# A change to a kernel

A Trainium2 kernel in raw Bass. Each change is traced through the code before it is run; then its result is given, and at the end why.

## The inputs

The reference program's inputs, by name, type and shape:

~~~text
L0_attn_x: float32 [2, 1024, 256]
L0_attn_slope_rate: float32 [16, 1, 1]
L0_attn_W_qkvu: float32 [1024, 256]
L0_attn_W_out: float32 [256, 256]
L0_ffn_wg: float32 [8, 256]
L0_ffn_sh_gate: float32 [512, 256]
L0_ffn_sh_up: float32 [512, 256]
L0_ffn_sh_down: float32 [256, 512]
L0_ffn_ex_gate: float32 [8, 512, 256]
L0_ffn_ex_up: float32 [8, 512, 256]
L0_ffn_ex_down: float32 [8, 256, 512]
L0_c: float32 [2, 256]
L0_wmod: float32 [256, 1536]
~~~

## The kernel

This version passes the check below. Parts that the changes do not touch are left out, as marked.

~~~python
import numpy as np
from contextlib import ExitStack
import concourse.bass as bass
from concourse import mybir
P = 128
B, S, D = 2, 1024, 256
KD = D // P
NH, DH = 16, 16
HP = P // DH
NT = B * S // P
NC = S // P
NE, FF, NSH = 8, 512, 8
# ... lines 13 to 19 left out
ROW = 2 * D + 4
# ... lines 21 to 25 left out
def build(nc, t):
# ... lines 27 to 29 left out
    with ctx:
# ... lines 31 to 44 left out
        sp = in_att(NH * P).bitcast(bf16).rearrange("p (a j h n) -> p a j h n", a=2, j=4, h=4)
# ... lines 46 to 48 left out
        h2s = sb("h2s", [P, NT, ROW], bf16)
        wqkvu = sb("wqkvu", [P, KD, 4 * D])
        kh = [wqkvu[:, b, 0:2 * D].rearrange("p (k n) -> p k n", n=P) for b in range(2)]
        woutg = sb("woutg", [P, B, KD, D])
# ... lines 53 to 56 left out
        ident, ones, rev, tok1, dummy = (keep(n) for n in ("ident", "ones", "rev", "tok1", "dummy"))
        slr, slc = keep("slr"), keep("slc")
        headm = keep("headm").rearrange("p (k n) -> p k n", k=KD)
        wg = keep("wg").rearrange("p (k n) -> p k n", k=KD)
# ... lines 61 to 69 left out
        bdec = sb("bdec", [P, KD])
# ... lines 71 to 74 left out
        mv2 = sb("mv2", [P, 2, 2])
        rs2 = sb("rs2", [P, 2, 6])
        logit = sb("logit", [P, NT, NE])
        wmod = h2s[:].rearrange("p t d -> p (t d)").bitcast(f32)[:, 0:KD * 6 * D].rearrange("p (k n) -> p k n", k=KD)
        epst = sb("epst", [P, 2])
        tmp = sb("tmp", [P, 11 * 2 * D + D + ROW - 2 * D])
# ... lines 81 to 91 left out
        kdec, vtok, qdec, kv = two(), two(), two_t(), two_t()
        um = carve(D).rearrange("p (k n) -> p k n", k=KD)
        ytok, sq, yT, xn2, h2, h2T = two(), two(), two_t(), two(), two(), two_t()
        used[0] = 0
        xg = [carve(ROW, bf16) for _ in range(2)]
        xT = [carve(2 * D, bf16) for _ in range(2)]
        sg = [carve(FF) for _ in range(2)]
        hf = [carve(FF) for _ in range(2)]
        hs = [carve(2 * FF, bf16) for _ in range(2)]
        yb = [carve(D) for _ in range(2)]
        hsT = [carve(2 * FF, bf16) for _ in range(2)]
        score = wx[:, NE * SLOT:SHARED_AT].bitcast(f32)
        decay = score[:, 0:NH * P].rearrange("p (h n) -> p h n", h=NH)
        sd = score[:, NH * P:2 * NH * P].rearrange("p (j h n) -> p j h n", j=4, h=4)
        def stage(x, q):
# ... lines 107 to 109 left out
            return wx[:].bitcast(f32)[:, bass.ds((x + 1) * (SLOT // 2) + q * PIECE, PIECE)]
# ... lines 111 to 117 left out
        def route3(dt=f32):
            return route(NT * NE, dt).rearrange("p (t e) -> p t e", t=NT)
        lm, ex, pr, eq, pick, m1, m2, pr2, pos = (route3() for _ in range(9))
        gbw = [rt[:, i * D:(i + 1) * D] for i in range(2)]
        mx, sm, rsm, p1, f1, p2, f2, den, rden = (route(NT) for _ in range(9))
        pool_w2 = route(2 * NT).rearrange("p (t a) -> p t a", t=NT)
        idx1, idx2 = route(NT, u32), route(NT, u32)
        picked = route(NT * NE // 2).bitcast(bf16)
        tiles_i, tiles_s = route(NE, i32), route(NE, i32)
        tiles_f, tiles_end, base = route(NE), route(NE), route(NE)
        gej = route(NG * NE).rearrange("p (j e) -> p j e", j=NG)
# ... lines 129 to 136 left out
        cbc = h2s[:].rearrange("p t d -> p (t d)").bitcast(f32)[:, KD * 6 * D:KD * (6 * D + B * P)].rearrange(
            "p (k b n) -> p k b n", k=KD, b=B)
        wout = h2s[:].rearrange("p t d -> p (t d)").bitcast(f32)[:, KD * (6 * D + B * P):KD * (7 * D + B * P)].rearrange(
            "p (k n) -> p k n", k=KD)
        ps = ctx.enter_context(nc.psum_tensor("ps", [P, 8, 512], f32))
        tabs = h2T.rearrange("p a k n -> p (a k n)")
        lag, causal, posn = tabs[:, 0:P], tabs[:, P:2 * P], tabs[:, 2 * P:3 * P + 1]
        early = sd.rearrange("p j h n -> p (j h n)").rearrange("p (a b c n) -> p a b c n", a=2, b=B, c=2)
        sgn, mag = early[:, 0], early[:, 1]
        def half(bank, at, n=P):
            return ps[:, bank, at:at + n]
        names = ("w c0 c mod z0 z1 lz v0 a0 v1 a1 v2 p2 v3 mc mr vm va st mv sdv rs nm xn tp he "
                 "qkp kh qkr qe ue "
                 "vp vr vb vl kp kd qd yt yte sh slo s sdm sg oe u umm kvv in_ sq y a r0 r x1 bs mv2 sd2 rc2 nm2 xn2 ha h h2 hi lo "
                 "tb hte lg le out cc ccb ge "
                 "cva cvd cvp fill ws wh wl rt rex rp sc1 sc2 mt2 "
                 "xt xe g u2 sl hh hi2 lo2 ht he2 yd ye acc gw gy meta0").split()
        s = {n: sem("s_" + n) for n in names}
        s_xg = [sem(f"s_xg{i}") for i in range(2)]
        s_x = [sem(f"s_xin{g}") for g in range(NT // GT)]
        s_st = [sem(f"s_st{i}") for i in range(2)]
        s_ld = [sem(f"s_ld{q}") for q in range(NPIECE)]
        s_qb = [sem(f"s_qb{i}") for i in range(2)]
# ... lines 160 to 183 stand in the diff
        def loop(eng, count, body):
            body(0)
            with eng.Fori(1, count) as i:
                body(i)
        def cols(tile):
            return bass.ts(tile, P)
        NF = NT + NG
        LO, MID, HI = 6, NT - 2, NT + 6
        LAST = HI + (NF - HI - 2) // 2 * 2
        def attention_over(e):
            e.wait_ge(s["le"], NT)
            e.wait_ge(s["lo"], NT)
            e.wait_ge(s["kvv"], KD * NT)
        def pipeline(eng, step, between=None, begin=-1):
            for f in range(-1, LO):
                if f >= begin:
                    step(f, f % 2)
                if between:
                    between(f)
            with eng.Fori(LO, MID, 2) as f:
                for j in range(2):
                    step(f + j, j, False)
            for f in range(MID, HI):
                step(f, f % 2)
            with eng.Fori(HI, LAST, 2) as f:
                for j in range(2):
                    step(f + j, j, True)
            for f in range(LAST, NF + 3):
                step(f, f % 2)
# ... lines 213 to 224 left out
        def place(g, p):
            c = (g - p) // 2
            return c + NC * p
        def weights(part, low):
            return low * NPIECE * PIECE + part * PIECE
        @block.sync
        def _(e):
# ... lines 232 to 249 left out
            e.dma_start(t["acc"][B * S:ACC, :], zeros[:, 0:D].bitcast(f32)).then_inc(s["fill"], 16)
            e.wait_ge(s["fill"], nfill + 16)
            def step(c, b):
                me = late(c, b, 0)
                if me is None:
                    return
                n, tile, _ = me
# ... lines 257 to 263 stand in the diff
            steps(e, step)
            def load_expert(x):
                for q in range(NPIECE):
                    if x:
                        e.wait_ge(s_ld[q], 16 * x)
                    e.dma_start(stage(x, q), t["wexp"][x, :, q, :]).then_inc(s_ld[q], 16)
            def load_rows(g, p, routed):
                if routed:
# ... lines 272 to 276 left out
                    e.dma_start(xg[p].bitcast(u32).unsqueeze(1),
                                t["xg"].rearrange("(j p) d -> p j d", p=P)[:, bass.ds(row, 1), :]).then_inc(s_xg[p], 16)
                else:
# ... lines 280 to 283 left out
                    e.dma_start(xg[p][:, 0:2 * D].unsqueeze(1), h2s[:, bass.ds(place(g, p), 1), 0:2 * D]).then_inc(s_xg[p], 16)
            def store_shared(g, p):
                wait(e, "ye", g + 1)
                e.dma_start(t["acc"][0:B * S, :].rearrange("(t p) d -> p t d", p=P)[:, bass.ds(place(g, p), 1), :],
                            yb[p].unsqueeze(1)).then_inc(s_st[p], 16)
# ... lines 289 to 291 left out
            e.wait_ge(s["qd"], NT)
            e.wait_ge(s["y"], NT)
            e.wait_ge(s["sg"], 4 * NT)
# ... lines 295 to 297 left out
            for x in range(NE):
# ... lines 299 to 304 left out
                if x + 2 < NE:
# ... lines 306 to 313 left out
            with e.Fori(NT + 6, end, 2) as g:
# ... lines 315 to 324 left out
        def _(e):
            for b in range(2):
                e.memset(qbd[b], 0.0).then_inc(s["z0"], 1)
            e.memset(kv, 0.0).then_inc(s["z1"], 1)
# ... lines 329 to 331 left out
                e.tensor_tensor(wx[:, at_ + weights(q, 1):at_ + weights(q, 1) + PIECE],
                                early_stage[:, q * PIECE:(q + 1) * PIECE],
                                wx[:, at_ + weights(q, 0):at_ + weights(q, 0) + PIECE], ALU.subtract).then_inc(s["wl"], 1)
            def step(c, b):
                if (me := late(c, b, 0)) is not None:
                    n, tile, p = me
# ... lines 338 to 349 stand in the diff
                    wait(e, "ha", n + 1)
                    wait(e, "tb", n - 1)
                    wait(e, "hi", n - 1)
                    e.tensor_tensor(h2[:, p], xn2[:, p], modr[:, p, 1], ALU.add).then_inc(s["h2"], 1)
                    wait(e, "hi", n + 1)
                    wait(e, "h2", n + 1)
                    e.tensor_tensor(h2s[:, bass.ds(tile, 1), D:2 * D], h2[:, p:p + 1, :],
                                    h2s[:, bass.ds(tile, 1), 0:D], ALU.subtract).then_inc(s["lo"], 1)
            steps(e, step)
# ... lines 359 to 367 left out
            def dispatch(which, tiles):
                for n in tiles:
                    e.indirect_dma_start(t["xg"], bass.IndirectOffsetOnAxis(ap=(idx1, idx2)[which][:, n:n + 1], axis=0),
                                         h2s[:, n, :].bitcast(u32), None).then_inc(s[("sc1", "sc2")[which]], 16)
# ... lines 372 to 376 left out
            e.tensor_copy(h2s[:, :, 2 * D:ROW].bitcast(f32), pool_w2).then_inc(s["mt2"], 1)
# ... lines 378 to 381 left out
            for g in range(NG):
# ... lines 383 to 386 left out
                e.indirect_dma_start(t["acc"], bass.IndirectOffsetOnAxis(ap=dst_i[:, g:g + 1], axis=0),
                                     yb[g % 2], None, compute_op=ALU.add).then_inc(s["acc"], 16)
        @block.scalar
        def _(e):
# ... lines 391 to 400 left out
            for k in range(KD):
                e.activation(dq[:, k, :], posn[:, 0:P], ACT.Exp, scale=nsl[:, NH + k:NH + k + 1])
                e.activation(bdec[:, k:k + 1], posn[:, P - 1:P], ACT.Exp, scale=nsl[:, NH + k:NH + k + 1]).then_inc(s["a1"], 1)
            e.activation(dk[:, :, :], slr.unsqueeze(2).to_broadcast([P, NH, DH]), ACT.Exp,
                         scale=npos[:, 0:1]).then_inc(s["p2"], 1)
            e.wait_ge(s["mv"], NT)
            e.activation(rs1[:, 0, :], mv1[:, :, 1], ACT.Sqrt, bias=epst[:, 0:1]).then_inc(s["sdv"], 1)
            e.wait_ge(s["ws"], 16 * NPIECE)
            for q in range(NPIECE):
                at_ = SHARED_AT
                e.activation(wx[:, at_ + weights(q, 0):at_ + weights(q, 0) + PIECE],
                             early_stage[:, q * PIECE:(q + 1) * PIECE], ACT.Copy).then_inc(s["wh"], 1)
            e.wait_ge(s["mc"], 1)
            with e.Fori(0, NT // GT // B) as i:
                for b in range(B):
                    g = i + NT // GT // B * b
                    e.wait_ge(s["tp"], GT * (B * i + b) + GT)
                    for k in range(KD):
                        ins = e.activation(hT[:, k, bass.ts(g, GT * P)], ps[:, 6 * b + k, :], ACT.Identity,
                                           scale=modc[:, 1, k, b:b + 1], bias=modc[:, 0, k, b:b + 1])
                    ins.then_inc(s["he"], 1)
            e.wait_ge(s["wl"], NPIECE)
            with e.Fori(0, NT // GT // B) as i:
                for b in range(B):
                    g = i + NT // GT // B * b
                    for j in range(2 * KD):
                        e.wait_ge(s["qkp"], 2 * KD * (B * i + b) + j + 1)
                        dst = (qT, kT)[j // KD]
# ... lines 429 to 481 stand in the diff
                e.activation(wx[:, bass.ds(x * SLOT + weights(q, 0), PIECE)], stage(x, q), ACT.Copy).then_inc(s["cva"], 1)
            def step(f, p, routed=None):
                if (y := tile_at(f, 2, p, routed)) and y[2]:
                    g, q, _ = y
                    wait(e, "ht", g - NT + 1)
                    if not isinstance(g, int) or g >= NT + 2:
                        wait(e, "yd", g - 1)
                    e.activation(hsT[q], ps[:, 5, :].bitcast(bf16), ACT.Copy).then_inc(s["he2"], 1)
                if (y := tile_at(f, 2, p, routed)) and y[2]:
                    g, q, _ = y
                    wait(e, "meta0", g - NT + 1)
                    if not isinstance(g, int) or g >= NT + 2:
                        wait(e, "ye", g - 1)
                    e.activation(gbw[q].unsqueeze(1), modr[:, 0, 3:4, :], ACT.Copy,
                                 scale=wrow[:, 0, bass.ds(g - NT, 1)]).then_inc(s["gw"], 1)
                if (y := tile_at(f, 0, p, routed)):
                    g, q, _ = y
                    shared = not y[2]
                    wait(e, "g", g + 1)
                    wait(e, "hh", g - 1)
                    e.activation(sg[q], ps[:, 1 + 2 * q, :], ACT.Silu).then_inc(s["sl"], 1)
                    if shared and q == 1:
                        split_high((g - 1) // 2, 2)
                    elif shared and not (isinstance(g, int) and g == 0):
                        split_high(g // 2, 0)
                    wait(e, "hh", g + 1)
                    inner_free(e, g, y[2])
                    if isinstance(g, int) and g == 0:
                        e.wait_ge(s["a"], NT)
                    e.activation(hs[q][:, 0:FF], hf[q], ACT.Copy).then_inc(s["hi2"], 1)
                    if shared and q == 0 and not (isinstance(g, int) and g == 0):
                        split_high(g // 2, 1)
            def ahead():
                e.wait_ge(s["u"], NT)
                e.wait_ge(s["in_"], NT)
                step(-1, 1)
                step(0, 0)
# ... lines 519 to 526 left out
            pipeline(e, step, extra, begin=1)
        @block.vector
        def _(e):
            e.memset(epst[:, 0:1], LN_EPS).then_inc(s["v1"], 1)
            e.memset(epst[:, 1:2], RMS_EPS).then_inc(s["v1"], 1)
            e.wait_ge(s["c"], 32)
            e.tensor_copy(identb[:], ident[:]).then_inc(s["v0"], 1)
            e.tensor_copy(onesb[:], ones[:]).then_inc(s["v0"], 1)
            e.tensor_scalar(ustrict[:], lag, 1.0, None, ALU.is_ge).then_inc(s["v0"], 1)
            e.tensor_scalar(nsl[:, 0:NH], slr[:, :], -1.0, None, ALU.mult).then_inc(s["v0"], 1)
            e.tensor_scalar(nsl[:, NH:NH + KD], slc[:, :], -1.0, None, ALU.mult).then_inc(s["v0"], 1)
            e.tensor_scalar(npos[:, :], posn[:, P:P + 1], -1.0, None, ALU.mult).then_inc(s["v0"], 1)
            e.wait_ge(s["a0"], 1)
            e.tensor_copy(cbc, cs[:].unsqueeze(3).to_broadcast([P, KD, B, P])).then_inc(s["ccb"], 1)
            e.wait_ge(s["mr"], 1)
            pm = half(6, 0, 2 * KD * B).rearrange("p (a k b) -> p a k b", a=2, k=KD)
            e.tensor_copy(modc[:, 0], pm[:, 0])
            e.tensor_scalar(modc[:, 1], pm[:, 1], 1.0, None, ALU.add).then_inc(s["mc"], 1)
# ... lines 545 to 554 left out
            e.scalar_tensor_tensor(out=rs1[:, 2, :], in0=mv1[:, :, 0], scalar=-1.0, in1=rs1[:, 1, :],
                                   op0=ALU.mult, op1=ALU.mult).then_inc(s["nm"], 1)
            e.wait_ge(s["nm"], 1)
            def normalise(i):
                for b in range(B):
                    for j in range(GT):
# ... lines 561 to 563 left out
                        e.tensor_scalar(xn[:, j:j + 1, :], xres[:, bass.ds(tile, 1), :], rs1[:, 1, bass.ds(tile, 1)],
                                        rs1[:, 2, bass.ds(tile, 1)], ALU.mult, ALU.add).then_inc(s["xn"], 1)
            loop(e, NT // GT // B, normalise)
            e.wait_ge(s["mr"], 2)
            for b in range(B):
                src = ps[:, 2 + 2 * b:4 + 2 * b, :].rearrange("p a (c n) -> p (a c) n", c=2)
                e.tensor_copy(modr[:, b, 1:2, :], src[:, 1:2])
                e.tensor_scalar(modr[:, b, 2:3, :], src[:, 2:3], 1.0, None, ALU.add).then_inc(s["vm"], 1)
                for j in (0, 3):
                    e.tensor_scalar(sgn[:, b, j // 3, :], src[:, j], 0.0, 2.0, ALU.is_ge, ALU.mult).then_inc(s["va"], 1)
                    e.wait_ge(s["va"], 2 * b + j // 3 + 1)
                    e.scalar_tensor_tensor(out=mag[:, b, j // 3, :], in0=sgn[:, b, j // 3, :], scalar=-1.0,
                                           in1=src[:, j], op0=ALU.add, op1=ALU.mult).then_inc(s["vb"], 1)
# ... lines 577 to 579 left out
            for b in range(B):
                for j in (0, 3):
                    e.scalar_tensor_tensor(out=modr[:, b, j, :], in0=sgn[:, b, j // 3, :], scalar=-1.0,
                                           in1=mag[:, b, j // 3, :], op0=ALU.add, op1=ALU.mult).then_inc(s["vm"], 1)
            e.wait_ge(s["vm"], 3 * B)
            e.wait_ge(s["w"], 32)
            for b in range(B):
                e.tensor_tensor(woutg[:, b], wout, modr[:, b, 0:1, :].to_broadcast([P, KD, D]), ALU.mult).then_inc(s["v3"], 1)
            e.wait_ge(s["a1"], NH)
            e.tensor_tensor(decay, decay, causal[:, :].unsqueeze(1).to_broadcast([P, NH, P]), ALU.mult).then_inc(s["lz"], 1)
            e.wait_ge(s["lz"], 1)
            e.wait_ge(s["p2"], 1)
            e.wait_ge(s["z1"], 1)
            def scores(n, j):
                wait(e, "s", 4 * n + j + 1)
                wait(e, "slo", 4 * n + j - 3)
                e.tensor_tensor(sd[:, j], ps[:, 2 + j % 2, :].rearrange("p (h n) -> p h n", h=4),
                                decay[:, 4 * j:4 * j + 4, :], ALU.mult).then_inc(s["sdm"], 1)
            def low(n, j):
# ... lines 599 to 616 stand in the diff
                if pr is not None:
                    wait(e, "r0", m + 1)
                    e.reciprocal(rs2[:, q, 1:2], rs2[:, q, 0:1]).then_inc(s["r"], 1)
                    wait(e, "r", m + 1)
# ... lines 621 to 661 stand in the diff
                count[0] += 1
                e.wait_ge(s["rt"], count[0])
            def over(a):
                return a.unsqueeze(2).to_broadcast([P, NT, NE])
            def routing():
                revb = rev[:, :].unsqueeze(1).to_broadcast([P, NT, NE])
                yield link(e.tensor_reduce(mx, logit[:], AX.X, ALU.max))
                yield link(e.tensor_tensor(lm, logit[:], over(mx), ALU.subtract))
                e.wait_ge(s["rex"], 1)
                yield link(e.tensor_reduce(sm, ex, AX.X, ALU.add))
                yield link(e.reciprocal(rsm, sm))
                yield link(e.tensor_tensor(pr, ex, over(rsm), ALU.mult))
                def first_largest(probs, largest, mark, onehot):
                    yield link(e.tensor_reduce(largest, probs, AX.X, ALU.max))
                    yield link(e.tensor_tensor(eq, probs, over(largest), ALU.is_equal))
                    yield link(e.tensor_tensor(pick, eq, revb, ALU.mult))
                    yield link(e.tensor_reduce(mark, pick, AX.X, ALU.max))
                    yield link(e.tensor_tensor(onehot, revb, over(mark), ALU.is_equal))
                yield from first_largest(pr, p1, f1, m1)
                yield link(e.scalar_tensor_tensor(out=pr2, in0=m1, scalar=-2.0, in1=pr, op0=ALU.mult, op1=ALU.add))
                yield from first_largest(pr2, p2, f2, m2)
                yield link(e.tensor_tensor(picked, m1.rearrange("p t e -> p (t e)"), m2.rearrange("p t e -> p (t e)"), ALU.add))
                yield link(e.tensor_tensor(den, p1, p2, ALU.add))
                yield link(e.reciprocal(rden, den))
                meta = h2s[:, :, 2 * D:ROW].bitcast(f32)
                e.tensor_tensor(meta[:, :, 0], p1, rden, ALU.mult)
                e.tensor_copy(meta[:, :, 1], tok1[:])
                e.tensor_tensor(pool_w2[:, :, 0], p2, rden, ALU.mult)
                yield link(e.tensor_copy(pool_w2[:, :, 1], tok1[:]))
                e.wait_ge(s["rp"], 1)
                yield link(e.tensor_scalar(tiles_i, half(5, NT * NE, NE), float(P - 1), None, ALU.add))
                yield link(e.tensor_scalar(tiles_s, tiles_i, 7, None, ALU.arith_shift_right))
                yield link(e.tensor_copy(tiles_f, tiles_s))
                yield link(e.tensor_tensor_scan(tiles_end, ones[:, 0:NE], tiles_f, 0.0, ALU.mult, ALU.add))
                yield link(e.tensor_tensor(base, tiles_end, tiles_f, ALU.subtract))
                yield link(e.tensor_scalar(base, base, float(P), None, ALU.mult))
                yield link(e.tensor_tensor(pos, half(5, 0, NT * NE).rearrange("p (t e) -> p t e", t=NT),
                                     base.unsqueeze(1).to_broadcast([P, NT, NE]), ALU.add))
                yield link(e.tensor_tensor(eq, pos, m1, ALU.mult))
                e.tensor_reduce(mx, eq, AX.X, ALU.add)
                yield link(e.tensor_tensor(pick, pos, m2, ALU.mult))
                yield link(e.tensor_reduce(sm, pick, AX.X, ALU.add))
                e.tensor_copy(idx1, mx)
                yield link(e.tensor_copy(idx2, sm))
                yield link(e.tensor_tensor(gej[0:1], jt[:, :].unsqueeze(2).to_broadcast([1, NG, NE]),
                                     tiles_end[0:1].unsqueeze(1).to_broadcast([1, NG, NE]), ALU.is_ge))
                yield link(e.tensor_reduce(slot_f[0:1], gej[0:1], AX.X, ALU.add))
                yield link(e.tensor_scalar(slot_f[0:1], slot_f[0:1], float(NE - 1), float(SLOT), ALU.min, ALU.mult))
                yield link(e.tensor_copy(slot_of[:], slot_f[0:1]))
                assert count[0] == RT_DONE, count[0]
            def split_low(x, q):
# ... lines 713 to 716 left out
                e.tensor_tensor(wx[:, bass.ds(x * SLOT + weights(q, 1), PIECE)], stage(x, q),
                                wx[:, bass.ds(x * SLOT + weights(q, 0), PIECE)], ALU.subtract).then_inc(
                                    s["cvd"], 2 if q == 1 and isinstance(x, int) and x < XPOOL else 1)
            def take_rows(f, p, routed):
                if (y := tile_at(f, -1, p, routed)):
                    g, q, _ = y
# ... lines 723 to 725 left out
                if (y := tile_at(f, -1, p, routed)) and y[2]:
                    g, q, _ = y
# ... lines 728 to 731 left out
                    e.tensor_scalar(zer[:, 0:1], m[:, 1:2], 0.0, dummy[:, 0:1], ALU.is_equal, ALU.mult).then_inc(s["ge"], 1)
                    e.tensor_scalar(wrow[:, 1, j], m[:, 1:2], float(S), m[:, 0:1], ALU.is_gt, ALU.mult).then_inc(s["ge"], 1)
                    wait(e, "ge", 2 * (g - NT + 1))
                    e.tensor_tensor(wrow[:, 0, j], m[:, 0:1], wrow[:, 1, j], ALU.subtract)
                    e.scalar_tensor_tensor(out=dst_i[:, j], in0=m[:, 1:2], scalar=-1.0, in1=zer[:, 0:1],
                                           op0=ALU.add, op1=ALU.add).then_inc(s["meta0"], 1)
            def step(f, p, routed=None):
                if not late_rows(f):
                    take_rows(f, p, routed)
                if (y := tile_at(f, 1, p, routed)):
                    g, q, _ = y
                    wait(e, "hi2", g + 1)
                    e.tensor_tensor(hs[q][:, FF:2 * FF], hf[q], hs[q][:, 0:FF], ALU.subtract).then_inc(s["lo2"], 1)
                if (y := tile_at(f, 0, p, routed)):
                    g, q, _ = y
                    shared = not y[2]
                    if shared and q == 1:
                        split_low((g - 1) // 2, 1)
                    wait(e, "u2", g + 1)
                    wait(e, "sl", g + 1)
                    e.tensor_tensor(hf[q], ps[:, 2 + 2 * q, :], sg[q], ALU.mult).then_inc(s["hh"], 1)
                    if shared and q == 0 and not (isinstance(g, int) and g == 0):
                        split_low(g // 2, 0)
                    if shared and q == 1 and not (isinstance(g, int) and g < 2 * XPOOL):
                        split_low((g - 1) // 2, 2)
                if (y := tile_at(f, 3, p, routed)):
                    g, q, _ = y
                    if y[2]:
                        r = g - NT
                        wait(e, "gw", r + 1)
                        e.scalar_tensor_tensor(out=gbw[q].unsqueeze(1), in0=modr[:, 1, 3:4, :], scalar=wrow[:, 1, bass.ds(r, 1)],
                                               in1=gbw[q].unsqueeze(1), op0=ALU.mult, op1=ALU.add).then_inc(s["gy"], 1)
                        wait(e, "yd", g + 1)
                        wait(e, "gy", g + 1)
                        if isinstance(g, int) and g < NT + 2:
                            e.wait_ge(s_st[q], 16 * NT // 2)
                        else:
                            wait(e, "acc", 16 * (g - 2 - NT + 1))
                        e.tensor_tensor(yb[q], ps[:, 6 + q, 0:D], gbw[q], ALU.mult).then_inc(s["ye"], 1)
                    else:
                        wait(e, s_st[q], 8 * (g - q))
                        wait(e, "yd", g + 1)
                        if isinstance(g, int) and g == 0:
                            e.wait_ge(s["h2"], NT)
                        e.tensor_tensor(yb[q], ps[:, 6 + q, 0:D], modr[:, q, 3, :], ALU.mult).then_inc(s["gy"], 1)
                        wait(e, "gy", g + 1)
                        e.tensor_tensor(yb[q].unsqueeze(1), yb[q].unsqueeze(1), xres[:, bass.ds(place(g, q), 1), :],
                                        ALU.add).then_inc(s["ye"], 1)
                if late_rows(f):
                    take_rows(f, p, routed)
            def ahead():
                e.wait_ge(s["u"], NT)
                e.wait_ge(s["in_"], NT)
                e.wait_ge(s["kvv"], KD * NT)
                step(-1, 1)
                step(0, 0)
# ... lines 788 to 792 left out
            def extra(f):
                for _ in range(share[f]):
# ... lines 795 to 797 left out
            pipeline(e, step, extra, begin=1)
            assert not list(todo)
        @block.tensor
        def _(e):
            e.wait_ge(s["a0"], 1)
            e.wait_ge(s["mod"], 16)
            for a in range(2):
                for k in range(KD):
                    for kk in range(KD):
                        ins = e.matmul(half(6, (a * KD + k) * B, B), wmod[:, kk, (a * KD + k) * P:(a * KD + k + 1) * P],
# ... lines 808 to 816 left out
            def turn(i):
                for b in range(B):
                    for j in range(GT):
# ... lines 820 to 823 left out
                        for k in range(KD):
                            ins = e.transpose(half(6 * b + k, j * P), xn[:, j, k * P:(k + 1) * P], ident[:])
# ... lines 826 to 832 left out
            def project(i):
                for b in range(B):
                    g = i + NT // GT // B * b
                    for j in range(2 * KD):
# ... lines 837 to 839 left out
                        for kk in range(KD):
                            ins = e.matmul(ps[:, j, :], wqkvu[:, kk, j * P:(j + 1) * P], hT[:, kk, bass.ts(g, GT * P)],
# ... lines 842 to 844 left out
            e.wait_ge(s["qe"], 2 * KD * NT // GT)
            e.wait_ge(s["v3"], B)
            def qk(n, tile, p, j):
                wait(e, "sdm", 4 * n + j - 1)
                if j == 0:
                    wait(e, s_qb[p], 16 * HP * (tile - NC * p + 1))
                k = j // 2
# ... lines 852 to 866 stand in the diff
                    for i, (a, v) in enumerate(PASSES):
                        ins = e.matmul(half(5, h * DH, DH), sp[:, a, j, h % 4, :], vp[:, p, v, h * DH:(h + 1) * DH],
# ... lines 869 to 875 stand in the diff
                    wait(e, "kh", n + 1)
                    for kk in range(KD):
                        ins = e.matmul(ps[:, 0, :], kh[p][:, KD + kk, :], wqkvu[:, kk, 2 * D:4 * D],
                                       start=kk == 0, stop=kk == KD - 1)
                    ins.then_inc(s["vp"], 1)
                    wait(e, "kd", n)
# ... lines 882 to 917 stand in the diff
                    for k in range(KD):
# ... lines 919 to 930 stand in the diff
                wait(e, "xe", g)
                for m in range(4):
                    ins = e.transpose(ps[:, 0, 0:D].bitcast(bf16)[:, m * P:(m + 1) * P], xg[p][:, m * P:(m + 1) * P], identb[:])
                ins.then_inc(s["xt"], 1)
            def slot(g, routed):
                if not routed:
                    return SHARED_AT
                return e.value_load(slot_of[0:1, bass.ds(g - NT, 1)], min_val=0, max_val=(NE - 1) * SLOT)
            def gate_up(g, p, routed):
                at_ = slot(g, routed)
                wait(e, "xe", g + 1)
                for part, name, free in ((0, "g", "sl"), (1, "u2", "hh")):
                    wait(e, free, g - 1)
                    n = 0
                    if not routed:
                        for m in range(KF):
                            for n in range(3 * KD):
                                k, (a, w) = n // 3, PASSES[n % 3]
                                off = at_ + weights(part, w) + k * FF + m * P
                                ins = e.matmul(half(1 + 2 * p + part, m * P), wx[:, off:off + P],
# ... lines 951 to 954 left out
                    for k in range(KD):
                        for a, w in PASSES:
                            ins = e.matmul(ps[:, 1 + 2 * p + part, :], xT[p][:, (2 * a + k) * P:(2 * a + k + 1) * P],
                                           wx[:, bass.ds(at_ + weights(part, w) + k * FF, FF)],
# ... lines 959 to 967 left out
            def down(g, p, routed):
# ... lines 969 to 976 left out
                for k in range(KF):
                    for a, w in PASSES:
                        ins = e.matmul(ps[:, 6 + p, 0:D], inner[:, (KF * a + k) * P:(KF * a + k + 1) * P],
                                       wx[:, bass.ds(at_ + weights(2, w) + k * D, D)],
# ... lines 981 to 983 left out
            def step(f, p, routed=None):
                if (y := tile_at(f, -1, p, routed)) and not late_rows(f):
                    turn_rows(*y)
                if (y := tile_at(f, 0, p, routed)):
                    if isinstance(f, int) and f == NT:
                        e.wait_ge(s["cvd"], NPIECE * NE)
                        e.wait_ge(s["cvp"], XPOOL)
                        e.wait_ge(s["rt"], RT_DONE)
                    gate_up(*y)
                if (y := tile_at(f, 2, p, routed)):
                    down(*y)
                if (y := tile_at(f, 1, p, routed)) and y[2]:
                    turn_inner(y[0], y[1])
                if late_rows(f):
                    turn_rows(NT, NT % 2, True)
# ... lines 999 to 1010 left out
            def ahead():
                e.wait_ge(s["vr"], 3 * NT)
                e.wait_ge(s["kd"], NT)
                e.wait_ge(s["sdm"], 4 * NT)
# ... lines 1015 to 1018 left out
            e.wait_ge(s["x1"], NT)
# ... lines 1020 to 1022 left out
def constants():
# ... lines 1024 to 1026 left out
    return dict(
# ... lines 1028 to 1030 left out
        headm=np.concatenate([same] * KD, 1),
        ident=np.eye(P, dtype=f),
# ... lines 1033 to 1076 left out
~~~

## The check

Each version is built for the chip and then run in the instruction-level simulator with its race detector on. The run must end, and the outputs must be finite and agree with the reference within bounds. A version can fail by a data race, a semaphore race, a deadlock, NaN or inf, wrong values, a read of memory that it has not written, or a refusal by the build. The simulator fills memory that was never written with NaN and refuses most reads of bytes that still belong to an earlier tile.

## Change 1, to the kernel above

~~~diff
--- before.py
+++ after.py
@@ -160,24 +160,22 @@
         PASSES = ((0, 0), (0, 1), (1, 0))
         block = ctx.enter_context(nc.Block())
         def late(c, b, k):
-            if k == 1:
-                c, b = (c - 1, 1) if b == 0 else (c, 0)
-            elif k == 2:
-                c = c - 1
+            c, b = c - (k + 1 - b) // 2, (b + k) % 2
             if isinstance(c, int) and not (0 <= c < NC):
                 return None
             return 2 * c + b, c + NC * b, b
         def steps(eng, step, ahead=None):
-            for c in range(2):
+            for c in range(3):
                 for b in range(2):
                     step(c, b)
-            with eng.Fori(2, NC) as c:
+            with eng.Fori(3, NC) as c:
                 for b in range(2):
                     step(c, b)
             step(NC, 0)
+            step(NC, 1)
             if ahead:
                 ahead()
-            step(NC, 1)
+            step(NC + 1, 0)
         def wait(eng, name, value):
             if not isinstance(value, int) or value > 0:
                 eng.wait_ge(s[name] if isinstance(name, str) else name, value)
@@ -257,7 +255,7 @@
                 if isinstance(c, int) and n == 0:
                     e.wait_ge(s["qe"], 2 * KD * NT // GT)
                     e.wait_ge(s["z0"], 2)
-                wait(e, "sg", 4 * n - 4)
+                wait(e, "s", 4 * n - 4)
                 for h in range(HP):
                     rows = slice(h * DH, (h + 1) * DH)
                     e.dma_start(qbd[b][rows, :, h, :], qT[rows, :, cols(tile)]).then_inc(s_qb[b], 16)
@@ -338,12 +336,14 @@
                     if isinstance(c, int) and n == 0:
                         e.wait_ge(s["qe"], 2 * KD * NT // GT)
                         e.wait_ge(s["p2"], 1)
-                    wait(e, "sg", 4 * n - 4)
+                    wait(e, "s", 4 * n - 4)
                     e.tensor_copy(kh[b], khT[:, :, cols(tile)]).then_inc(s["kh"], 1)
+                    wait(e, "in_", n - 1)
                     e.tensor_tensor(qdec[:, b], qT[:, :, cols(tile)], dq[:, :, :], ALU.mult).then_inc(s["qd"], 1)
                     wait(e, "vr", 3 * n + 2)
+                    wait(e, "sg", 4 * n - 4)
                     e.tensor_tensor(vp[:, p, 1], vtok[:, p, :], vp[:, p, 0], ALU.subtract).then_inc(s["vl"], 1)
-                if (me := late(c, b, 2)) is not None:
+                if (me := late(c, b, 3)) is not None:
                     n, tile, p = me
                     wait(e, "xn2", n + 1)
                     e.tensor_tensor(xn2[:, p], xn2[:, p], modr[:, p, 2], ALU.mult).then_inc(s["ha"], 1)
@@ -429,53 +429,50 @@
                         e.activation(dst[:, j % KD, bass.ts(g, GT * P)], ps[:, j, :], ACT.Silu).then_inc(s["qe"], 1)
             e.wait_ge(s["z1"], 1)
             def step_attention(c, b):
-                if (pr := late(c, b, 1)) is not None:
+                me, pr, pp = late(c, b, 0), late(c, b, 2), late(c, b, 3)
+                def high(j):
+                    if me is not None:
+                        wait(e, "sdm", 4 * n + j + 1)
+                        wait(e, "sg", 4 * n + j - 3)
+                        e.activation(sp[:, 0, j], sd[:, j], ACT.Copy).then_inc(s["sh"], 1)
+                if pr is not None:
                     m, _, q = pr
                     wait(e, "y", m + 1)
                     wait(e, "r0", m - 1)
                     e.activation(sq[:, q], half(5, 0, D), ACT.Square, accum_out=rs2[:, q, 5:6]).then_inc(s["sq"], 1)
-                def high(me, j):
-                    if me is not None:
-                        n = me[0]
-                        wait(e, "sdm", 4 * n + j + 1)
-                        wait(e, "sg", 4 * n + j - 3)
-                        e.activation(sp[:, 0, j], sd[:, j], ACT.Copy).then_inc(s["sh"], 1)
-                if (me := late(c, b, 0)) is not None:
+                if me is not None:
                     n, tile, p = me
                     wait(e, "vp", n + 1)
                     wait(e, "sg", 4 * n - 4)
+                    wait(e, "u", n - 1)
                     e.activation(vtok[:, p, :], half(0, 0, D), ACT.Copy).then_inc(s["vr"], 1)
                     e.activation(vp[:, p, 0], half(0, 0, D), ACT.Copy).then_inc(s["vr"], 1)
                     wait(e, "y", n - 1)
                     e.activation(utok[:, p], half(0, D, D), ACT.Copy).then_inc(s["vr"], 1)
-                me = late(c, b, 0)
-                high(me, 0)
+                high(0)
                 if pr is not None:
                     wait(e, "yt", m + 1)
                     wait(e, "a", m - 1)
                     e.activation(yT[:, q], half(7, D, D).rearrange("p (k n) -> p k n", k=KD), ACT.Copy).then_inc(s["yte"], 1)
                     wait(e, "sq", m + 1)
                     e.activation(rs2[:, q, 0:1], rs2[:, q, 5:6], ACT.Sqrt, scale=1.0 / D, bias=epst[:, 1:2]).then_inc(s["r0"], 1)
-                high(me, 1)
-                high(me, 2)
-                if (me := late(c, b, 2)) is not None:
-                    n, tile, p = me
-                    wait(e, "h2", n + 1)
-                    e.activation(h2s[:, bass.ds(tile, 1), 0:D], h2[:, p:p + 1, :], ACT.Copy).then_inc(s["hi"], 1)
-                if (me := late(c, b, 1)) is not None:
-                    n, tile, p = me
-                    wait(e, "mv2", n + 1)
-                    e.activation(rs2[:, p, 2:3], mv2[:, p, 1:2], ACT.Sqrt, bias=epst[:, 0:1]).then_inc(s["sd2"], 1)
-                if (me := late(c, b, 2)) is not None:
-                    n, tile, p = me
-                    wait(e, "tb", n + 1)
-                    wait(e, "lg", n - 1)
-                    e.activation(h2T[:, p], half(4, 0, D).rearrange("p (k n) -> p k n", k=KD), ACT.Copy).then_inc(s["hte"], 1)
-                high(late(c, b, 0), 3)
-                if (me := late(c, b, 2)) is not None:
-                    n, tile, p = me
-                    wait(e, "lg", n + 1)
-                    e.activation(logit[:, bass.ds(tile, 1), :], half(4, D, NE).unsqueeze(1), ACT.Copy).then_inc(s["le"], 1)
+                if pp is not None:
+                    w, place_w, r = pp
+                    wait(e, "h2", w + 1)
+                    e.activation(h2s[:, bass.ds(place_w, 1), 0:D], h2[:, r:r + 1, :], ACT.Copy).then_inc(s["hi"], 1)
+                high(1)
+                high(2)
+                if pp is not None:
+                    wait(e, "tb", w + 1)
+                    wait(e, "lg", w - 1)
+                    e.activation(h2T[:, r], half(4, 0, D).rearrange("p (k n) -> p k n", k=KD), ACT.Copy).then_inc(s["hte"], 1)
+                if pr is not None:
+                    wait(e, "mv2", m + 1)
+                    e.activation(rs2[:, q, 2:3], mv2[:, q, 1:2], ACT.Sqrt, bias=epst[:, 0:1]).then_inc(s["sd2"], 1)
+                high(3)
+                if pp is not None:
+                    wait(e, "lg", w + 1)
+                    e.activation(logit[:, bass.ds(place_w, 1), :], half(4, D, NE).unsqueeze(1), ACT.Copy).then_inc(s["le"], 1)
             def split_high(x, q):
                 wait(e, "cvd", NPIECE * x)
                 e.wait_ge(s_ld[q], 16 * x + 16)
@@ -599,18 +596,29 @@
                 wait(e, "sh", 4 * n + j + 1)
                 e.tensor_tensor(sp[:, 1, j], sd[:, j], sp[:, 0, j], ALU.subtract).then_inc(s["slo"], 1)
             def step_attention(c, b):
-                me, pr = late(c, b, 0), late(c, b, 1)
+                me, va, pr = late(c, b, 0), late(c, b, 1), late(c, b, 2)
                 if pr is not None:
                     m, mt, q = pr
                     wait(e, "sg", 4 * m + 4)
                     wait(e, "vr", 3 * m + 3)
                     wait(e, "yt", m - 1)
                     e.tensor_tensor(ytok[:, q], half(5, 0, D), utok[:, q], ALU.mult).then_inc(s["y"], 1)
+                if va is not None:
+                    v, _, r = va
+                    wait(e, "u", v + 1)
+                    e.tensor_tensor(um, half(6, 0, D).rearrange("p (k n) -> p k n", k=KD), headm[:], ALU.mult).then_inc(s["umm"], 1)
                 if me is not None:
                     n, tile, p = me
                     wait(e, "kp", n + 1)
                     wait(e, "u", n - 1)
                     e.tensor_tensor(kdec[:, p, :], half(1, 0, D), dk[:].rearrange("p h d -> p (h d)"), ALU.mult).then_inc(s["kd"], 1)
+                if va is not None:
+                    wait(e, "umm", v + 1)
+                    wait(e, "in_", v + 1)
+                    for k in range(KD):
+                        e.scalar_tensor_tensor(out=kv[:, r, k, :], in0=kv[:, r, k, :], scalar=bdec[:, k:k + 1],
+                                               in1=um[:, k, :], op0=ALU.mult, op1=ALU.add).then_inc(s["kvv"], 1)
+                if me is not None:
                     scores(n, 0)
                     scores(n, 1)
                     low(n, 0)
@@ -621,41 +629,32 @@
                     wait(e, "a", m + 1)
                     e.scalar_tensor_tensor(out=xres[:, bass.ds(mt, 1), :], in0=half(7, 0, D).unsqueeze(1), scalar=rs2[:, q, 1:2],
                                            in1=xres[:, bass.ds(mt, 1), :], op0=ALU.mult, op1=ALU.add).then_inc(s["x1"], 1)
-                if pr is not None:
                     wait(e, "x1", m + 1)
                 if me is not None:
+                    low(n, 1)
                     scores(n, 2)
-                    low(n, 1)
                 if pr is not None:
                     e.bn_stats(st2[:, q, :], xres[:, bass.ds(mt, 1), :]).then_inc(s["bs"], 1)
                     wait(e, "bs", m + 1)
                     wait(e, "nm2", m - 1)
                 if me is not None:
-                    scores(n, 3)
+                    low(n, 2)
                 if pr is not None:
                     e.bn_aggr(mv2[:, q, :], st2[:, q, :]).then_inc(s["mv2"], 1)
                 if me is not None:
-                    low(n, 2)
-                    wait(e, "u", n + 1)
-                    e.tensor_tensor(um, half(6, 0, D).rearrange("p (k n) -> p k n", k=KD), headm[:], ALU.mult).then_inc(s["umm"], 1)
+                    scores(n, 3)
                 if pr is not None:
                     wait(e, "sd2", m + 1)
                     e.reciprocal(rs2[:, q, 3:4], rs2[:, q, 2:3]).then_inc(s["rc2"], 1)
                     wait(e, "rc2", m + 1)
                     e.scalar_tensor_tensor(out=rs2[:, q, 4:5], in0=mv2[:, q, 0:1], scalar=-1.0, in1=rs2[:, q, 3:4],
                                            op0=ALU.mult, op1=ALU.mult).then_inc(s["nm2"], 1)
-                if me is not None:
-                    low(n, 3)
-                    wait(e, "umm", n + 1)
-                    wait(e, "in_", n + 1)
-                    for k in range(KD):
-                        e.scalar_tensor_tensor(out=kv[:, p, k, :], in0=kv[:, p, k, :], scalar=bdec[:, k:k + 1],
-                                               in1=um[:, k, :], op0=ALU.mult, op1=ALU.add).then_inc(s["kvv"], 1)
-                if pr is not None:
                     wait(e, "nm2", m + 1)
                     wait(e, "h2", m - 1)
                     e.tensor_scalar(xn2[:, q:q + 1, :], xres[:, bass.ds(mt, 1), :], rs2[:, q, 3:4], rs2[:, q, 4:5],
                                     ALU.mult, ALU.add).then_inc(s["xn2"], 1)
+                if me is not None:
+                    low(n, 3)
             count = [0]
             def link(ins):
                 ins.then_inc(s["rt"], 1)
@@ -852,15 +851,16 @@
                 e.matmul(ps[:, 2 + j % 2, :], kh[p][:, k, :],
                          qbd[p][:, k, 4 * (j % 2):4 * (j % 2) + 4, :].rearrange("p h n -> p (h n)"),
                          start=True, stop=True).then_inc(s["s"], 1)
-            def inter(n, p, k):
-                if k == 0:
-                    wait(e, "sq", n)
-                    wait(e, "y", n)
-                    wait(e, "qd", n + 1)
-                    wait(e, "kvv", KD * (n - 1))
-                ins = e.matmul(half(5, k * P), qdec[:, p, k, :], kv[:, p, k, :], start=k == 0, stop=False, skip_group_check=True)
-                if k == 1:
-                    ins.then_inc(s["in_"], 1)
+            def inter(n, p):
+                wait(e, "sq", n)
+                wait(e, "y", n)
+                wait(e, "qd", n + 1)
+                wait(e, "kvv", KD * (n - 1))
+                wait(e, "vl", n + 1)
+                for k in range(KD):
+                    ins = e.matmul(half(5, k * P), qdec[:, p, k, :], kv[:, p, k, :], start=k == 0, stop=False,
+                                   skip_group_check=True)
+                ins.then_inc(s["in_"], 1)
             def values(n, p, j):
                 wait(e, "slo", 4 * n + j + 1)
                 for h in range(4 * j, 4 * j + 4):
@@ -869,7 +869,7 @@
                                        start=False, stop=i == 2, skip_group_check=True)
                 ins.then_inc(s["sg"], 1)
             def step_attention(c, b):
-                me, pr, pp = late(c, b, 0), late(c, b, 1), late(c, b, 2)
+                me, va, pr, pp = (late(c, b, k) for k in range(4))
                 if me is not None:
                     n, tile, p = me
                     wait(e, "vr", 3 * n)
@@ -882,36 +882,33 @@
                     for k in range(KD):
                         ins = e.transpose(half(1, k * P), kh[p][:, k, :], ident[:])
                     ins.then_inc(s["kp"], 1)
-                    qk(n, tile, p, 0)
-                if pr is not None:
-                    m, mt, q = pr
-                    wait(e, "y", m + 1)
-                    wait(e, "x1", m)
-                    for k in range(KD):
-                        ins = e.transpose(half(7, D + k * P), ytok[:, q, k * P:(k + 1) * P], ident[:])
-                    ins.then_inc(s["yt"], 1)
-                if me is not None:
-                    qk(n, tile, p, 1)
-                    inter(n, p, 0)
-                    inter(n, p, 1)
-                if pr is not None:
-                    wait(e, "yte", m + 1)
-                    for k in range(KD):
-                        ins = e.matmul(half(7, 0, D), yT[:, q, k, :], woutg[:, q, k, :], start=k == 0, stop=k == KD - 1)
-                    ins.then_inc(s["a"], 1)
-                if me is not None:
-                    qk(n, tile, p, 2)
-                    wait(e, "vl", n + 1)
-                    values(n, p, 0)
-                    qk(n, tile, p, 3)
-                    values(n, p, 1)
-                if pp is not None:
-                    m2, _, q2 = pp
-                    wait(e, "h2", m2 + 1)
-                    wait(e, "le", m2)
-                    for k in range(KD):
-                        ins = e.transpose(half(4, k * P), h2[:, q2, k * P:(k + 1) * P], ident[:])
-                    ins.then_inc(s["tb"], 1)
+                if va is not None:
+                    v, _, r = va
+                    inter(v, r)
+                for j in range(4):
+                    if va is not None:
+                        values(v, r, j)
+                    if me is not None:
+                        qk(n, tile, p, j)
+                    if j == 0 and pr is not None:
+                        m, _, q = pr
+                        wait(e, "y", m + 1)
+                        wait(e, "x1", m)
+                        for k in range(KD):
+                            ins = e.transpose(half(7, D + k * P), ytok[:, q, k * P:(k + 1) * P], ident[:])
+                        ins.then_inc(s["yt"], 1)
+                    if j == 1 and pr is not None:
+                        wait(e, "yte", m + 1)
+                        for k in range(KD):
+                            ins = e.matmul(half(7, 0, D), yT[:, q, k, :], woutg[:, q, k, :], start=k == 0, stop=k == KD - 1)
+                        ins.then_inc(s["a"], 1)
+                    if j == 2 and pp is not None:
+                        w, _, r2 = pp
+                        wait(e, "h2", w + 1)
+                        wait(e, "le", w)
+                        for k in range(KD):
+                            ins = e.transpose(half(4, k * P), h2[:, r2, k * P:(k + 1) * P], ident[:])
+                        ins.then_inc(s["tb"], 1)
                 if me is not None:
                     wait(e, "kd", n + 1)
                     wait(e, "umm", n)
@@ -919,12 +916,10 @@
                         ins = e.matmul(half(6, k * P), kdec[:, p, k * P:(k + 1) * P], vtok[:, p, k * P:(k + 1) * P],
                                        start=True, stop=True)
                     ins.then_inc(s["u"], 1)
-                    values(n, p, 2)
-                    values(n, p, 3)
                 if pp is not None:
-                    wait(e, "hte", m2 + 1)
+                    wait(e, "hte", w + 1)
                     for k in range(KD):
-                        ins = e.matmul(half(4, D), h2T[:, q2, k, :], wg[:, k, :], start=k == 0, stop=k == KD - 1)
+                        ins = e.matmul(half(4, D), h2T[:, r2, k, :], wg[:, k, :], start=k == 0, stop=k == KD - 1)
                     ins.then_inc(s["lg"], 1)
             def turn_rows(g, p, routed):
                 wait(e, s_xg[p], 8 * (g - p) + 16)
~~~

### Trace

1. Hunks in order.
 - `late` becomes `c - (k + 1 - b) // 2, (b + k) % 2`; `steps` peels three trips and ends with (NC,1), `ahead`, (NC+1,0).
 - Sync: the `qbd` guard changes from `sg` to `s`.
 - Pool: the `kh` guard is `s`; new waits `in_` before `qdec` and `sg` before `vp[:, p, 1]`; the h2 part moves to lateness 3.
 - Scalar: reordered; y work at lateness 2, h2 work at 3; new `wait(e, "u", n - 1)` before `vtok`.
 - Vector: y at lateness 2; `um`/`kvv` at lateness 1, moved early; `low`/`scores` reordered.
 - Tensor: `inter` and `values` (bank 5) run at lateness 1, interleaved with `qk` (banks 2/3); `yt`/`a` (bank 7) at 2, `tb`/`lg` (bank 4) at 3; `u` (bank 6) at 0.

2. Indices. k=1: b=0 gives (c-1,1), b=1 gives (c,0). k=2: (c-1,b). k=3: b=0 gives (c-2,1), b=1 gives (c-1,0). With i=2c+b these are tiles i-1, i-2, i-3. The peel ends at c=2; the first dynamic trip has c=3, where k=3 gives tile 3, so nothing is negative. Last: (7,1) is i=15; (8,0) has v=15, m=14, w=13; (8,1) has m=15, w=14; (9,0) has only w=15. Every tile is handled once per stage. In the dynamic loop c runs 3..7, so all lateness values are valid.

3. `qbd` and `kh` under `s`. Readers of `kh[p]` for tile n-2 are the `vp` matmul, the `kp` transpose and `qk`; in tensor order the first two precede `qk`. The Trainium skill says MATMULs start and complete in program order, so `s` at 4n-4 covers all three. In the attention steps `qbd` is read by `qk` only. `s_qb[p]` gets HP·16 per tile; the next batch for that slot starts after `s` shows the earlier batch was consumed, so counts do not mix.

4. Two-slot buffers whose lifetimes grew. Does slot parity still suffice?
 - `qdec[:, b]`: read by `inter(n-2)`; guarded by `in_` ≥ n-1.
 - `vp[:, p]`: read by `values(n-2)`; Scalar waits `sg` 4n-4 and Pool waits it before `vp[:, p, 1]`.
 - `vtok[:, p]`: read by `u(n-2)`, guarded by `u` ≥ n-1; and by Pool's subtract, where `inter` waits `vl`, so `sg` 4n-4 implies that read is over.
 - `utok[:, p]`: read by y of n-2; `wait(e, "y", n - 1)`.
 - `kdec[:, p]`: `u` ≥ n-1.
 All close.

5. `sp` and `sd`. `high(n, j)` waits `sg` 4n+j-3, that is `values(n-1, j)`. `low(n, j)` waits `sh` 4n+j+1, so it inherits that order for `sp[:, 1, j]`. `scores` writes `sd[:, j]` after `slo` 4n+j-3, which followed `sh`, so both readers of the old value are done.

6. State `kv`. `inter(v)` waits `kvv` KD*(v-1), meaning tile v-2, same batch r. `kvv(v)` waits `in_` v+1 before overwriting. For v=2: `inter(2)` needs kvv 2, produced for tile 0. `um` is one buffer: written and read on Vector only, with `wait(e, "umm", v + 1)` before the read. Bank 6: `um` reads after `u` v+1, and the next u waits `umm` n. Closed.

7. PSUM banks.
 - Bank 5: y(m) waits sg 4m+4; the Square waits y; `inter(v)` waits `sq` v and `y` v, which are tile m's. Only `inter` then `values` write this bank in the step, so the start flag of `inter` clears no other group's bits; the second half relies on cleared bits, as the Trainium skill's has_written rule allows.
 - Banks 2/3: `qk(n, j)` waits sdm 4n+j-1; for j=0 that is (n-1, 2), the previous reader of bank 2; for j=1, (n-1, 3) on bank 3.
 - Bank 7: `yt` waits `x1` m; `a` waits `yte` m+1, so Scalar's read ends before the matmul; Vector reads after `a`.
 - Bank 4: `tb` waits `le` w, `lg` waits `hte`.
 - Bank 0: `vr` 3n. Bank 1: `kd` n.

8. Does a middle step deadlock? Take i=8 (n=8, v=7, m=6, w=5).
 Pool gives kh(8); PE does vp, kp. Vector y(6) needs sg 28, from PE step 7; then Scalar's Square and vtok. Vector `um(7)` needs u 8, the end of PE step 7. `kdec(8)` needs kp. PE `inter(7)` has y, sq, qd, vl from earlier; this frees `kvv(7)`.
 PE values(7,0), whose slo came in Vector step 7, then qk(8,0); Vector scores 0; PE `yt(6)`, values 1, qk 1; Vector scores 1. Scalar high(0), then yte and r0; PE `a(6)`; Vector low 0, r, x1.
 Vector low 1 needs `high(1)`, behind Scalar's wait for h2(5). Pool reaches h2(5) after vl(8), which needs the first two `vr` increments and `sg` 28, both already given; xn2(5) came in Vector step 7. So high(1) proceeds.
 PE qk(8,2) needs sdm 33, done. Scalar high(2) follows scores(8,2). PE tb(5) needs h2 6 and le 5; then qk(8,3) needs sdm 34. Scalar hte, then sd2, whose mv2 is produced before scores(8,3) on Vector. Vector rc2, nm2, xn2 (h2 5, tile 4, Pool step 7), then low 3 after high(3). PE u needs kd 9 and umm 8, the latter from this step's `um(7)`. Then lg and le. No cycle.

9. First and last steps. At i=0 there is no va: PE runs vp, kp, qk 0..3 and u, where `umm` 0 emits no wait. At i=1, `inter(0)` needs qd 1, vl 1. At (8,0) me is None and `high` emits nothing; `values(15, *)` still run. Python names: `high` closes over `n`, assigned before its first real call.

10. Small statistics. `rs2[:, q, 0:1]` of tile m-2 was read by the reciprocal; the writer waits `yt` m+1, behind `x1` m, so later than that read. `rs2[:, q, 2:3]` waits mv2 m+1, which follows the old reciprocal in Vector order and the wait on rc2. `mv2[:, q]` is rewritten after nm2 m-1. `xn2[:, q]` waits h2 m-1. `h2[:, p]` waits tb and hi at n-1. Closed.

11. `ahead` and aliased scratch. It runs after (8,1), leaving only w=15, which uses h2, xn2, h2T and bank 4; before the change it likewise left only the last h2 tile. Did the move of `values` past `u` weaken Sync's `sg` 4·NT? values(15,3) comes at (8,0), after u(15) at (7,1), so kdec and vtok are dead; qdec and kv are read by `inter`, before those values. Scalar waits u, in_, and `a` NT before `hs`; Vector waits kvv. `y` NT and `a` NT are both reached in (8,1). The carve order's start is left out (81–91), but these waits cover every buffer except the h2 group on either reading.

12. Weighing. No fault survives. The riskiest new access is `kvv` updating `kv[:, r]` a step after the tile's scores, while `inter` reads it; `wait(e, "in_", v + 1)` on Vector and `wait(e, "kvv", KD * (n - 1))` in `inter` close it both ways. The residual doubt lies in the left-out overlay and `ahead` lines. The forecast is a pass.

Verdict before the run: it passes the check (chance of passing: 88 in 100).

### Result

The version failed with a data race.

~~~text
RaceCondition: Single-core race (core 0)
READ(tmp) without proper synchronization with prior op WRITE(tmp) which is Activation instruction #55, but this READ is only synchronized with Activation instructions through #54.
Prior Instruction I-1188 : ACT Activation wait:S[s_vp]>=1 out=[dt.float32@tmp_set+1028:[[5892, 128], [1, 256]]] in=[dt.float32@ps_set:[[4096, 128], [1, 256]], 0, 1, 0] func=ActivationFunctionType.Copy  update:S[s_vr]++1
Current Instruction I-3292 :  PE Matmult wait:S[s_kd]>=1 out=[dt.float32@ps_set+3072:[[4096, 128], [1, 128]]] in=[dt.float32@tmp_set+1028:[[5892, 128], [1, 128]], dt.float32@tmp_set+516:[[5892, 128], [1, 128]]] start_tensor_calc=True stop_tensor_calc=True tile_size=(128, 128) tile_position=(0, 0) 
~~~

## Trying a fix

The message pairs Scalar's Copy into `vtok[:, 0, :]` (`tmp`+1028, after `s_vp` >= 1, giving the first `s_vr`) with the first `u` matmul of tile 0 into bank 6 (`ps`+3072), which reads `vtok` at +1028 and `kdec` at +516. That matmul waits `kd` n + 1 and `umm` n only; `kdec` comes from `kp`, so neither proves the copy. Formerly `wait(e, "vl", n + 1)` stood before `values(n, p, 0)`, ahead of `u`, and Pool's `vl` follows `vr` 3n + 2. The change moved it into `inter`, which runs for tile n-1. Tensor's `vr` 3n also proves only tile n-1. Step 4 checked the buffer's reuse, not this read. The matmul needs `vr` 3n + 1, directly before it; waiting for `vl` would add Pool needlessly. `values` and `y` keep their own `vl` and `vr` waits.

~~~diff
--- before.py
+++ after.py
@@ -912,4 +912,5 @@
                 if me is not None:
                     wait(e, "kd", n + 1)
+                    wait(e, "vr", 3 * n + 1)
                     wait(e, "umm", n)
                     for k in range(KD):
~~~

Scalar gives three `vr` per tile and the `vtok` copy gives the first, so 3n + 1 covers it; later increments come from the same in-order engine. The copy needs `vp` n + 1, `sg` 4n - 4 and `u` n - 1, all issued by Tensor before this wait, and a Square whose `y` needs older `values`, so no cycle forms. The remaining risk is a second fault behind the first, mainly in the left-out overlay and `ahead` lines. Chance of passing: 87 in 100.

The patched version passed the check.

The run confirms the cure in the simulator; the patched version was not run on a chip. The wait takes no part of the change back. From tile 2 on it adds no order, because `a` waits for `yte`, which Scalar gives after that step's `vtok`; in effect it holds back only `u` of tiles 0 and 1. A wait for `vl` n + 1 at the same place would also do, at the price of waiting for Pool.

## Why change 1 failed

The rule comes from the message and the Trainium skill's overview: engines order only through semaphores. Before the change the `vl` wait gave the order for the same tile, through Pool.

With it gone, nothing else covers the read at n = 0: `vr` 3n is 0, `kh` 1 does not depend on `vtok`, and `qk` waits at most for `sdm` 2, given by `scores(0, 1)` ahead of `low(0, 0)`. Tile 1 likely lacked the order too (not run). Nothing orders this pair on a chip either, so stale operands are possible there; not run.

The trace in hindsight. Step 4 went wrong. It asked of `vtok[:, p]` only whether the old tile's readers were finished ("guarded by `u` ≥ n-1" and, for Pool's subtract, `sg` 4n-4), and never whether the new tile's reader waits for its write. Step 9 walked the failing trip itself, "At i=0 there is no va: PE runs vp, kp, qk 0..3 and u", and of the waits before `u` it checked only that `umm` 0 emits none. Step 8 chose i=8, where `wait(e, "yte", m + 1)` supplies the order, so the gap could not show there.

Listing every wait left before `u` at n = 0, namely `kh` 1, the `qk` waits and `kd` 1, and following each to its producer would have shown none behind the Scalar copy into `vtok`. Step 12's "No fault survives" is therefore false, and it named the wrong access as riskiest.

To carry over. When a software-pipelining change moves a stage that carries a wait to a later tile, recheck for every trip, and above all for the first ones, where older stages are absent, that every reader left in the original stage is still ordered after this tile's write, by its own wait or through a chain of waits.
